# A change to a kernel

A Trainium2 kernel in Tile. Each change is traced through the code before it is run; then its result is given, and at the end why.

## The inputs

From the reference program:

~~~python
kernel_name = 'mk_adj_ffn_d2_adj_256_031f82'
~~~

The reference program's inputs, by name, type and shape:

~~~text
x: float32 [32, 512, 256]
adj: int32 [32, 512, 512]
L0_gnn_W: float32 [4, 256, 64]
L0_gnn_a_src: float32 [4, 5, 64]
L0_gnn_a_dst: float32 [4, 5, 64]
L0_gnn_bias: float32 [4, 64]
L0_gnn_ln_gamma: float32 [4, 64]
L0_gnn_ln_beta: float32 [4, 64]
L0_ffn_W_in: float32 [256, 1160]
L0_ffn_conv_w: float32 [640, 4]
L0_ffn_conv_b: float32 [640]
L0_ffn_dt_bias: float32 [8]
L0_ffn_A_log: float32 [8]
L0_ffn_D: float32 [8]
L0_ffn_norm_w: float32 [512]
L0_ffn_W_out: float32 [512, 256]
L0_ffn_W_lin: float32 [256, 256]
L0_ffn_b_lin: float32 [256]
L1_gnn_W: float32 [256, 256]
L1_gnn_a: float32 [512]
L1_ffn_W_ih: float32 [1024, 256]
L1_ffn_W_hh: float32 [1024, 256]
L1_ffn_b_ih: float32 [1024]
L1_ffn_b_hh: float32 [1024]
L1_ffn_W_lin: float32 [2, 256]
L1_ffn_b_lin: float32 [2]
L1_ffn_fw_att: float32 [1, 256]
L1_ffn_bw_att: float32 [1, 256]
~~~

## The kernel

This version passes the check below. Parts that the changes do not touch are left out, as marked.

~~~python
import itertools
from contextlib import ExitStack
import concourse.bass as bass
import concourse.tile as tile
from concourse import mybir
from concourse.masks import make_identity
from concourse._compat import with_exitstack
F32 = mybir.dt.float32
I32 = mybir.dt.int32
BF16 = mybir.dt.bfloat16
U8 = mybir.dt.uint8
AF = mybir.ActivationFunctionType
ALU = mybir.AluOpType
AX = mybir.AxisListType
PSUM = bass.MemoryType.PSUM
DRAM = bass.MemoryType.DRAM
P = 128
N = 512
NT = N // P
D = 256
DK = D // P
H0, HO, T0 = 4, 64, 5
DI, DS, NH, HD = 512, 64, 8, 64
NC = DI // P
DIN = 2 * DI + 2 * DS + NH
# ... lines 26 to 31 stand in the diff
CH = 16
class Consts:
    pass
def setup_consts(nc, const):
    c = Consts()
    c.ident = const.tile([P, P], F32, name="ident")
    make_identity(nc, c.ident)
    c.mhalf = const.tile([P, 16], F32, name="mhalf")
    nc.gpsimd.memset(c.mhalf, -0.5)
    return c
def rstd_of(nc, small, c, var, n, eps, scale=1.0):
    ve = small.tile([P, n], F32, tag=f"ve{n}", name="ve")
    nc.gpsimd.tensor_scalar(ve, var, scale, eps, ALU.mult, ALU.add)
    rs = small.tile([P, n], F32, tag=f"rs{n}", name="rs")
    nc.gpsimd.tensor_tensor(rs, ve, c.mhalf[:, :n], ALU.pow)
    return rs
def layernorm(nc, small, c, dst, src, n):
    st = small.tile([P, n, 6], F32, tag=f"bnst{n}", name="bnst")
    mv = small.tile([P, n, 2], F32, tag=f"bnmv{n}", name="bnmv")
    for i in range(n):
        nc.vector.bn_stats(st[:, i, :], src[:, i, :])
        nc.vector.bn_aggr(mv[:, i, :], st[:, i, :])
    rs = rstd_of(nc, small, c, mv[:, :, 1], n, LN_EPS)
    for i in range(n):
        nc.vector.tensor_scalar(
            dst[:, i, :], src[:, i, :], mv[:, i, 0:1], rs[:, i : i + 1], ALU.subtract, ALU.mult
        )
def layers_per_batch(ctx, tc, c, a, X3, odd=None):
    nc = tc.nc
# ... lines 61 to 69 stand in the diff
        t = (pool or wp).tile([P, src.shape[0] // P, cols], F32, name=name)
        nc.sync.dma_start(out=t, in_=src.rearrange("(k p) c -> p k c", p=P))
        return t
    def load_row(src, name):
# ... lines 74 to 87 stand in the diff
    w0t = load_k(a.w0t, D, "w0t", wset)
    asrc = load_k(a.asrc, T0, "asrc", wset)
    adst = load_k(a.adst, T0, "adst", wset)
    bias0 = load_row(a.bias0, "bias0")
    gamma = load_row(a.gamma, "gamma")
    beta = load_row(a.beta, "beta")
    win = load_k(a.win, DIN, "win")
# ... lines 95 to 98 left out
    dcol = load_k(a.dcol, 1, "dcol")
    normw = load_k(a.normw, 1, "normw", wset)
    woutt = load_k(a.woutt, DI, "woutt", wset)
# ... lines 102 to 143 left out
    else:
# ... lines 145 to 151 left out
        ):
            for half in range(2):
                pw = score_weights0(vec, half, f"pwa{n}_{half}")
                for k in range(DK):
                    for to, f in places:
                        nc.vector.tensor_scalar(
                            sw0[:, k, to : to + H0].rearrange("p (j two) -> p j two", two=2)[:, :, half],
# ... lines 159 to 164 left out
        sgn0 = wp.tile([3 * H0, 1], F32, name="sgn0")
        nc.vector.memset(sgn0, 1.0)
        nc.vector.memset(sgn0[: 2 * H0], -1.0)
        sgn1 = wp.tile([3, 1], F32, name="sgn1")
        nc.vector.memset(sgn1, 1.0)
        nc.vector.memset(sgn1[:2], -1.0)
        neg1 = wp.tile([P, 1], F32, name="neg1")
# ... lines 172 to 184 stand in the diff
    nc.vector.tensor_scalar(convw, convw, 0.5, None, ALU.mult)
    nc.vector.tensor_scalar(convb, convb, 0.5, None, ALU.mult)
    aneg = wp.tile([P, NH], F32, name="aneg")
    nc.scalar.activation(aneg, alog, AF.Exp)
    nc.vector.tensor_scalar(aneg, aneg, -1.0, None, ALU.mult)
    wc = wp.tile([P, NC, D], F32, name="wc")
    for cc in range(NC):
        pw = bank(f"pwc{cc}")
        for k in range(DK):
            nc.tensor.matmul(
                pw[:, :D], woutt[:, k, cc * P : (cc + 1) * P], wlin[:, k, :],
                start=(k == 0), stop=(k == DK - 1),
            )
        nc.vector.tensor_scalar(wc[:, cc, :], pw[:, :D], normw[:, cc, :], None, ALU.mult)
    setup.close()
    io = ctx.enter_context(tc.tile_pool(name="io", bufs=2))
    one = ctx.enter_context(tc.tile_pool(name="one", bufs=1))
    two = ctx.enter_context(tc.tile_pool(name="two", bufs=2))
    def transposed(src, tag, name, pool):
        dst = one.tile([P, DK, N], F32, tag=tag, name=name)
        for k in range(DK):
            pt = bank(f"p{name}_{k}", pool)
# ... lines 207 to 223 left out
    def scores(w, msk, pbc, bias, pool, name):
        for it in range(NT):
            pw = bank(f"pw{name}_{it}", pool)
            nc.scalar.activation(pw, pbc, AF.Identity, bias=bias(it))
            nc.vector.copy_predicated(w[:, it, :], msk[:, it, :], pw)
    def softmax_T(w, wT, slope, sums, pool, name):
        mx = small.tile([P, NT], F32, tag=f"mx{slope}", name=f"mx{name}")
        for it in range(NT):
# ... lines 232 to 239 left out
        for it in range(NT):
# ... lines 241 to 244 left out
            pt = bank(f"pT{name}_{it}", pool)
# ... lines 246 to 252 left out
    def after0(b, state, x, o, hn):
        of = o.rearrange("p i d -> p (i d)")
# ... lines 255 to 259 left out
        mean = small.tile([P, G], F32, tag="mean", name=f"mean{b}")
        nc.vector.tensor_reduce(mean, og, AX.X, ALU.add)
        nc.vector.tensor_scalar(mean, mean, 1.0 / HO, None, ALU.mult)
        nc.vector.tensor_tensor(og, og, mean.unsqueeze(2).to_broadcast([P, G, HO]), ALU.subtract)
        yield
        sq = two.tile([P, NT, D], F32, tag="rowa", name=f"sq{b}")
        nc.scalar.activation(sq, o, AF.Square)
        vs = small.tile([P, G], F32, tag="vs", name=f"vs{b}")
        nc.vector.tensor_reduce(vs, sq.rearrange("p i (h e) -> p (i h) e", h=H0), AX.X, ALU.add)
        rs = rstd_of(nc, small, c, vs, G, 1e-6, scale=1.0 / HO)
        nc.vector.tensor_tensor(og, og, rs.unsqueeze(2).to_broadcast([P, G, HO]), ALU.mult)
        nc.gpsimd.tensor_tensor(o, o, gamma.unsqueeze(1).to_broadcast([P, NT, D]), ALU.mult)
        nc.gpsimd.tensor_tensor(x, x, o, ALU.add)
# ... lines 273 to 279 stand in the diff
        xn = two.tile([P, NT, D], F32, tag="rowa", name=f"xn{b}")
        layernorm(nc, small, c, xn, x, NT)
        nc.gpsimd.tensor_tensor(x, x, beta.unsqueeze(1).to_broadcast([P, NT, D]), ALU.add)
        msk = one.tile([P, T0 + 1, NT, N], U8, tag="msk", name=f"msk{b}")
        for t in range(T0 + 1):
            nc.vector.tensor_scalar(msk[:, t], adj, float(t), None, ALU.is_equal)
        msk1 = two.tile([P, NT, N], U8, tag="msk1", bufs=3, name=f"msk1_{b}")
        nc.vector.tensor_scalar(msk1, adj, 0.0, None, ALU.is_gt)
        yield
        xT = transposed(xn, "xT", f"xT{b}", psa)
        hn = one.tile([P, NT, D], F32, tag="hn", name=f"hn{b}")
        project(hn, xT, w0, f"hn{b}", psa)
        yield
        ed = one.tile([P, N], F32, tag="ed", name=f"ed{b}")
        esn = one.tile([P, NT, H0 * T0], F32, tag="esn", name=f"esn{b}")
# ... lines 295 to 299 left out
        for it in range(NT):
            for k in range(DK):
                nc.tensor.matmul(
                    pes[:, it * P : (it + 1) * P], xT[:, k, it * P : (it + 1) * P], was[:, k, :],
                    start=(k == 0), stop=(k == DK - 1),
                )
        nc.scalar.copy(esn, pes.rearrange("p (i r) -> p i r", i=NT)[:, :, : H0 * T0])
        yield
        sums = small.tile([P, H0, NT], F32, tag="sums", name=f"sums{b}")
        avT = two.tile([P, 2, N], F32, tag="rowa", name=f"avT{b}")
        for h in range(H0):
            w = two.tile([P, NT, N], F32, tag="w", name=f"w{b}_{h}")
            nc.vector.tensor_scalar(w, msk[:, 0], NEG, None, ALU.mult)
            for t in range(T0):
                r = T0 * h + t
                pbc = bank(f"pbe{b}_{r}", psa)
                nc.tensor.matmul(
                    pbc, c.ident[:, r : r + 1].to_broadcast([P, P]), ed, start=True, stop=True
                )
                scores(w, msk[:, t + 1], pbc, lambda it: esn[:, it, r : r + 1], psw, f"{b}_{r}")
                yield
            wT = two.tile([P, NT, N], F32, tag="wT", name=f"wT{b}_{h}")
            yield from softmax_T(w, wT, 0.01, sums[:, h, :], psa, f"{b}_{h}")
            r0 = (h % 2) * HO
            pa = bank(f"pav{b}_{h}", psa)
            for j in range(NT):
                nc.tensor.matmul(
                    pa[r0 : r0 + HO, :], hn[:, j, h * HO : (h + 1) * HO], wT[:, j, :],
                    start=(j == 0), stop=(j == NT - 1),
                )
            nc.scalar.copy(avT[r0 : r0 + HO, h // 2, :], pa[r0 : r0 + HO, :])
            yield
        rinv = small.tile([P, NT, H0], F32, tag="rinv", name=f"rinv{b}")
        nc.vector.reciprocal(rinv, sums.rearrange("p h i -> p i h"))
        o = two.tile([P, NT, D], F32, tag="rowa", name=f"o{b}")
        for j in range(NT // 2):
            pt = bank(f"pavT{b}_{j}", psa)
# ... lines 337 to 353 left out
    def exponents(gT, sw, sgn, most, n, tag, name):
        pr = bank(f"pr{name}", psa)
        for k in range(DK):
            nc.tensor.matmul(pr[: 32 + 4 * n], sw[:, k, :], gT[:, k, :], start=(k == 0), stop=(k == DK - 1))
        nc.vector.tensor_reduce(most, pr[32 : 32 + 4 * n], AX.X, ALU.max)
        mx = small.tile([3 * n, 1], F32, tag=f"mx{tag}", name=f"mx{name}")
        nc.vector.tensor_tensor(mx, most[: 3 * n], sgn, ALU.mult)
        rows = one.tile([3 * n, N], F32, tag=f"rows{tag}", name=f"rows{name}")
        nc.scalar.activation(rows, pr[: 3 * n], AF.Exp, bias=mx)
        pc = bank(f"pc{name}", psa)
        for j in range(NT):
            nc.tensor.transpose(
                pc[:, j * 2 * n : (j + 1) * 2 * n], rows[: 2 * n, j * P : (j + 1) * P], c.ident[: 2 * n, : 2 * n]
            )
        cols = small.tile([P, NT, 2 * n], F32, tag=f"cols{tag}", name=f"cols{name}")
        nc.vector.tensor_copy(cols.rearrange("p j r -> p (j r)"), pc[:, : NT * 2 * n])
        return rows, cols
    def weighted(rows, cols, n, h, adjT, name):
        pb = bank(f"pb{name}", psw)
        r = 2 * n + h
        nc.tensor.matmul(pb, c.ident[: 3 * n, r : r + 1].to_broadcast([3 * n, P]), rows, start=True, stop=True)
        w = two.tile([P, NT, N], F32, tag="w", name=f"w{name}")
        for j in range(NT):
            u = two.tile([P, N], F32, tag="u", name=f"u{name}_{j}")
            nc.scalar.activation(u, pb, AF.Relu, bias=neg1, scale=cols[:, j, h : h + 1])
# ... lines 379 to 385 stand in the diff
        xn = two.tile([P, NT, D], F32, tag="rowa", name=f"xn{b}")
        layernorm(nc, small, c, xn, x, NT)
        nc.gpsimd.tensor_tensor(x, x, beta.unsqueeze(1).to_broadcast([P, NT, D]), ALU.add)
        msk = one.tile([P, NT, N], BF16, tag="msk", name=f"msk{b}")
        nc.vector.tensor_scalar(msk, adj, 1.0, None, ALU.is_equal)
        sq = two.tile([P, NT, N], BF16, tag="w", name=f"sqa{b}")
        nc.scalar.activation(sq, adj, AF.Square, bias=neghalf, accum_out=chk[:, b : b + 1])
        yield
        xT = transposed(xn, "xT", f"xT{b}", psa)
# ... lines 395 to 401 stand in the diff
                nc.tensor.matmul(
                    pm[:, i * P : (i + 1) * P], msk[:, i, j * P : (j + 1) * P], identb, start=True, stop=True
                )
            nc.scalar.copy(adjT[:, j, :], pm)
            if j % 2:
                yield
        hn = one.tile([P, NT, D], F32, tag="hn", name=f"hn{b}")
        hb = one.tile([P, NT, H0, HO + 1], F32, tag="hb", name=f"hb{b}")
        for j in range(NT // 2):
            pp = bank(f"phn{b}_{j}", psa)
            for i in range(2):
                it = 2 * j + i
                for k in range(DK):
                    nc.tensor.matmul(
                        pp[:, i * D : (i + 1) * D], xT[:, k, it * P : (it + 1) * P], w0[:, k, :],
# ... lines 417 to 454 left out
    def mamba(b, state):
        x = state["x"]
        xm = two.tile([P, NT, D], F32, tag="row", bufs=1, name=f"xm{b}")
# ... lines 458 to 462 left out
        pd = bank(f"pdt{b}")
# ... lines 464 to 475 left out
        ee = small.tile([P, NT, NH], F32, tag="ee", name=f"ee{b}")
        nc.vector.scalar_tensor_tensor(ee, raw, -1.0, raw, ALU.mult, ALU.min)
        nc.scalar.activation(ee, ee, AF.Exp)
        u = small.tile([P, NT, NH], F32, tag="u", name=f"u{b}")
        nc.vector.tensor_scalar(u, ee, 2.0, None, ALU.add)
        nc.vector.reciprocal(u, u)
        nc.vector.tensor_tensor(u, u, ee, ALU.mult)
        u2 = small.tile([P, NT, NH], F32, tag="u2", name=f"u2{b}")
        nc.vector.tensor_tensor(u2, u, u, ALU.mult)
        q = small.tile([P, NT, NH], F32, tag="q", name=f"q{b}")
        nc.vector.tensor_scalar(q, u2, 2.0 / 17, None, ALU.mult)
        for m in (15, 13, 11, 9, 7, 5, 3):
            nc.vector.scalar_tensor_tensor(q, q, 2.0 / m, u2, ALU.add, ALU.mult)
# ... lines 489 to 511 stand in the diff
            for k in range(DK):
                nc.tensor.matmul(
# ... lines 514 to 529 stand in the diff
            nc.scalar.activation(
                acc, pz, AF.Identity, bias=convb[:, cc, :], scale=convw[:, cc, 3:4]
            )
            for k in range(2, -1, -1):
                s = 3 - k
                nc.vector.scalar_tensor_tensor(
                    acc[:, s:], pz[:, : N - s], convw[:, cc, k : k + 1], acc[:, s:], ALU.mult, ALU.add
                )
            nc.scalar.activation(pz, acc, AF.Tanh)
            if cc < NC:
# ... lines 540 to 558 stand in the diff
                nc.tensor.transpose(
                    px[:, cc * P : (cc + 1) * P], xh[:, cc, s * P : (s + 1) * P], c.ident
                )
            nc.vector.tensor_tensor(
                xdt[:, s, :].rearrange("p (h e) -> p h e", h=NH),
                px.rearrange("p (h e) -> p h e", h=NH),
                dt[:, s, :].unsqueeze(2).to_broadcast([P, NH, HD]),
# ... lines 566 to 613 stand in the diff
        yield
        for i in range(NT):
# ... lines 616 to 622 stand in the diff
                x[:, i, :], po[:, :D], rr[:, i : i + 1], x[:, i, :], ALU.mult, ALU.add
            )
        yield
    def after1(b, x, v):
        em = two.tile([P, NT, D], F32, tag="rowa", name=f"em{b}")
        nc.vector.tensor_scalar(em, v, 0.0, None, ALU.min)
        nc.scalar.activation(em, em, AF.Exp)
        vf, ef, xf = (t.rearrange("p i d -> p (i d)") for t in (v, em, x))
        nc.vector.scalar_tensor_tensor(vf, vf, 0.0, ef, ALU.max, ALU.add)
        nc.vector.scalar_tensor_tensor(xf, vf, -1.0, xf, ALU.add, ALU.add)
        nc.sync.dma_start(out=X3[:, b, :].rearrange("(i p) d -> p i d", p=P), in_=x)
        yield
    def attention1(b, state):
        x, msk1 = state["x"], state["msk1"]
        xg = two.tile([P, NT, D], F32, tag="rowa", name=f"xg{b}")
# ... lines 638 to 641 left out
        project(wh, gT, w1, f"wh{b}", psa)
        yield
        pfi = bank(f"pfi{b}")
        for it in range(NT):
# ... lines 646 to 649 left out
                )
        fi = small.tile([P, 2 * NT], F32, tag="fi", name=f"fi{b}")
        nc.vector.tensor_copy(fi, pfi[:, : 2 * NT])
        pfj = bank(f"pfj{b}")
        for k in range(DK):
            nc.tensor.matmul(
                pfj, wa[:, k, 1:2].to_broadcast([P, P]), gT[:, k, :], start=(k == 0), stop=(k == DK - 1)
            )
        w = two.tile([P, NT, N], F32, tag="w", name=f"v{b}")
        nc.vector.tensor_scalar(w, msk1, 1.0, -NEG, ALU.subtract, ALU.mult)
        scores(w, msk1, pfj, lambda it: fi[:, 2 * it : 2 * it + 1], psw, f"v{b}")
        yield
        sum1 = small.tile([P, NT], F32, tag="sum1", name=f"sum1_{b}")
        qT = two.tile([P, NT, N], F32, tag="wT", name=f"qT{b}")
        yield from softmax_T(w, qT, 0.2, sum1, psa, f"v{b}")
        rinv1 = small.tile([P, NT], F32, tag="rinv1", name=f"rinv1_{b}")
        nc.vector.reciprocal(rinv1, sum1)
        v = two.tile([P, NT, D], F32, tag="rowa", name=f"ov{b}")
        for it in range(NT):
            po = bank(f"pov{b}_{it}")
            for j in range(NT):
                nc.tensor.matmul(
                    po[:, :D], qT[:, j, it * P : (it + 1) * P], wh[:, j, :],
                    start=(j == 0), stop=(j == NT - 1),
                )
            nc.vector.tensor_scalar(v[:, it, :], po[:, :D], rinv1[:, it : it + 1], None, ALU.mult)
        yield
        yield from after1(b, x, v)
    def plain1(b, state):
        x, adjT = state["x"], state["adjT"]
# ... lines 680 to 705 left out
        for it in range(NT):
            po = bank(f"pov{b}_{it}", psa)
# ... lines 708 to 737 left out
    if odd is not None:
# ... lines 739 to 746 left out
        nc.vector.tensor_reduce(fine[:, 1:2], chk, AX.X, ALU.min)
        nc.vector.tensor_tensor(fine[:, 0:1], fine[:, 0:1], fine[:, 1:2], ALU.mult)
        for most, n in ((mall0, H0), (mall1, 1)):
            pair = wp.tile([4 * n, n], F32, name=f"pair{n}")
            nc.vector.tensor_tensor(pair, c.ident[: 4 * n, 2 * n : 3 * n], c.ident[: 4 * n, 3 * n : 4 * n], ALU.add)
            pf = bank(f"pmost{n}")
            nc.tensor.matmul(pf[:nb, :n], most, pair, start=True, stop=True)
            low = wp.tile([nb, n], F32, name=f"low{n}")
            nc.vector.tensor_scalar(low, pf[:nb, :n], EXP_MAX, None, ALU.is_le)
            nc.vector.tensor_reduce(fine[:nb, 1:2], low, AX.X, ALU.min)
            nc.vector.tensor_tensor(fine[:, 0:1], fine[:, 0:1], fine[:, 1:2], ALU.mult)
        pf = bank("pfine")
        nc.tensor.matmul(pf[:1, :1], fine[:, 0:1], ones[:, 0:1], start=True, stop=True)
        nc.vector.tensor_scalar(odd, pf[:1, :1], P - 0.5, None, ALU.is_lt)
def recurrence(ctx, tc, c, a, X3, out):
# ... lines 762 to 768 stand in the diff
    ch = ctx.enter_context(tc.tile_pool(name="rc", bufs=2))
    small = ctx.enter_context(tc.tile_pool(name="rsm", bufs=2))
    psg = ctx.enter_context(tc.tile_pool(name="psg", bufs=3, space=PSUM))
    psx = ctx.enter_context(tc.tile_pool(name="psx", bufs=2, space=PSUM))
    wih = wp.tile([P, DK, Q, W], F32, name="wih")
    whh = wp.tile([P, DK, Q, W], F32, name="whh")
    bg = wp.tile([P, Q, W], F32, name="bg")
    bg2 = ch.tile([P, Q, W], F32, tag="x3", name="bg2")
    nc.vector.memset(wih[:, :, :, 4 * J :], 0.0)
    nc.vector.memset(whh[:, :, :, 4 * J :], 0.0)
    nc.vector.memset(bg, 0.0)
    nc.vector.memset(bg2, 0.0)
    order = (1, 0, 3, 2)
    for n, g in enumerate(order):
# ... lines 783 to 818 left out
    one = wp.tile([P, GB], F32, name="one")
# ... lines 820 to 833 left out
    NX = CH // 4
    def normalised(t0, out_):
        mv = small.tile([P, NX, 2], F32, tag="mv", name=f"mv{t0}")
        rs = [None]
        xs = []
        for n in range(NX):
            xt = xp_.tile([P, D], F32, tag=f"xt{n}", name=f"xt{t0}_{n}")
            nc.sync.dma_start(out=xt, in_=X3[t0 + 4 * n : t0 + 4 * n + 4].rearrange("t b d -> (t b) d"))
            xs.append(xt)
        def stats(n):
            bs = small.tile([P, 6], F32, tag="bs", name=f"bs{t0}_{n}")
            nc.vector.bn_stats(bs, xs[n])
            nc.vector.bn_aggr(mv[:, n, :], bs)
            if n == NX - 1:
                rs[0] = rstd_of(nc, small, c, mv[:, :, 1], NX, LN_EPS)
        def norm(n):
            nc.vector.tensor_scalar(
                xs[n], xs[n], mv[:, n, 0:1], rs[0][:, n : n + 1], ALU.subtract, ALU.mult
            )
        def turn(n):
            pt = psx.tile([P, DK, P], F32, tag="px", name=f"pxt{t0}_{n}")
# ... lines 855 to 866 stand in the diff
            nc.sync.dma_start(
                out=x3[q * GB : (q + 1) * GB],
                in_=X3[t0 : t0 + CH, :, q * J : (q + 1) * J].rearrange("t b j -> b t j"),
            )
        todo = []
        n = CH // 2
        for s in (slice(0, n), slice(n, CH)):
            r = R[:, t0 + s.start : t0 + s.stop, :]
            pf = pp[:, s.start : s.stop, :]
            pb = pp[:, s.start + 1 : s.stop + 1, :]
            m = gh[:, s, :]
            bc = [P, n, J]
            def one_(r=r, s=s):
                nc.vector.tensor_tensor(r, x3[:, s, :], hh[:, s, :], ALU.add)
            def two_(m=m, pf=pf):
                nc.vector.tensor_tensor(m, pf, fw.unsqueeze(1).to_broadcast(bc), ALU.mult)
            def three(r=r, m=m):
                nc.vector.tensor_tensor(r, r, m, ALU.add)
            def four(m=m, pb=pb):
                nc.vector.tensor_tensor(m, pb, bw.unsqueeze(1).to_broadcast(bc), ALU.mult)
            def five(r=r, m=m):
# ... lines 888 to 921 stand in the diff
        for t in range(T + 1):
            s = t % CH
            last = t == T
            if s == 0 and not last:
                t0 = t
                hh_was, gh_was, pp_was = hh, gh, pp
                hh = ch.tile([P, CH, J], F32, tag="hh", name=f"hh{t0}")
                gh = ch.tile([P, CH, J], F32, tag="gh", name=f"gh{t0}")
# ... lines 930 to 965 stand in the diff
                z = z2
            if t:
# ... lines 968 to 982 stand in the diff
        nc.vector.tensor_tensor(tot, pp[:, CH, :], bw, ALU.mult)
        step = min(32, T)
        for i, t0 in enumerate(range(0, T, step)):
            r = R[:, t0 : t0 + step, :]
            nc.vector.tensor_tensor(r, r, tot.unsqueeze(1).to_broadcast([P, step, J]), ALU.add)
            for q in range(Q):
                nc.sync.dma_start(
                    out=out[:, t0 : t0 + step, q * J : (q + 1) * J], in_=r[q * GB : (q + 1) * GB]
# ... lines 991 to 994 left out
def kernel_body(ctx: ExitStack, tc: tile.TileContext, a, out):
    nc = tc.nc
    nb = a.x.shape[0]
    const = ctx.enter_context(tc.tile_pool(name="const", bufs=1))
# ... lines 999 to 1001 left out
    odd = const.tile([1, 1], I32, name="odd")
# ... lines 1003 to 1069 left out
~~~

## The check

Each version is built for the chip and then run in the instruction-level simulator with its race detector on. The run must end, and the outputs must be finite and agree with the reference within bounds. A version can fail by a data race, a semaphore race, a deadlock, NaN or inf, wrong values, a read of memory that it has not written, or a refusal by the build. The simulator fills memory that was never written with NaN and refuses most reads of bytes that still belong to an earlier tile. Tile gives a tile its slot at its first write; tiles of one tag take their slots in the order in which the code first writes them, while other ready work may be reordered; a deadlock over slots is found when the kernel is built. The race detector takes semaphore waits and drains, with what follows from them, as order. Queue order serves between TensorE's matmuls and transposes, except in the row-tile case below; on another engine it does not order a compute instruction's write after an earlier compute instruction's read, whatever the distance. It also counts as data races, when nothing orders them, two engines on one PSUM bank and 32-partition quadrant, reads included; two matmuls from different row tiles of one tiling mode into one bank and quadrant; and two Pool instructions in which different Q7 cores both read or both write the same 16 partitions, the cores being counted from each operand's start partition. A wait on an engine's compute instruction covers its earlier compute instructions. Most reads of SBUF or PSUM bytes last written under another tensor's name are refused, padding included.

## Change 1, to the kernel above

~~~diff
--- before.py
+++ after.py
@@ -26,6 +26,7 @@
 NEG = -1.0e9
 LN_EPS = 1e-5
 MIN_F32 = -3.0e38
+LOW = -1.0e30
 TINY, HUGE = 1.0e-25, 1.0e37
 EXP_MAX = 80.0
 GB = 32
@@ -61,9 +62,9 @@
     nb = a.x.shape[0]
     wp = ctx.enter_context(tc.tile_pool(name="wp", bufs=1))
     small = ctx.enter_context(tc.tile_pool(name="small", bufs=3))
-    psw = ctx.enter_context(tc.tile_pool(name="psw", bufs=2 if odd is not None else 3, space=PSUM))
-    psa = ctx.enter_context(tc.tile_pool(name="psa", bufs=3 if odd is not None else 2, space=PSUM))
-    psr = ctx.enter_context(tc.tile_pool(name="psr", bufs=3, space=PSUM))
+    psw = ctx.enter_context(tc.tile_pool(name="psw", bufs=2, space=PSUM))
+    psa = ctx.enter_context(tc.tile_pool(name="psa", bufs=2, space=PSUM))
+    psr = ctx.enter_context(tc.tile_pool(name="psr", bufs=4, space=PSUM))
     def bank(name, pool=psr):
         return pool.tile([P, 512], F32, tag="bank", name=name)
     def load_k(src, cols, name, pool=None):
@@ -74,14 +75,36 @@
         t = wp.tile([P, src.shape[1]], F32, name=name)
         nc.sync.dma_start(out=t, in_=src.to_broadcast([P, src.shape[1]]))
         return t
-    tri = wp.tile([P, 512], F32, name="tri")
-    nc.gpsimd.memset(tri, 1.0)
-    nc.gpsimd.affine_select(
-        tri, tri, pattern=[[1, 512]], base=0, channel_multiplier=-1,
-        compare_op=ALU.is_ge, fill=0.0,
-    )
+    tri = wp.tile([P, P], F32, name="tri")
+    late = wp.tile([P, P], F32, name="late")
     ones = wp.tile([P, P], F32, name="ones")
     nc.gpsimd.memset(ones, 1.0)
+    nc.gpsimd.affine_select(
+        tri, ones, pattern=[[1, P]], base=0, channel_multiplier=-1, compare_op=ALU.is_ge, fill=0.0,
+    )
+    nc.vector.tensor_tensor(late, ones, tri, ALU.subtract)
+    masked = wp.tile([P, P], BF16, name="masked")
+    nc.vector.tensor_scalar(masked, late, LOW, None, ALU.mult)
+    identb = wp.tile([P, P], BF16, name="identb")
+    nc.vector.tensor_copy(identb, c.ident)
+    lane = wp.tile([P, 32], F32, name="lane")
+    nc.vector.tensor_reduce(lane, c.ident.rearrange("p (i k) -> p k i", k=32), AX.X, ALU.add)
+    low = wp.tile([P, 1], F32, name="low")
+    high = wp.tile([P, 1], F32, name="high")
+    nhigh = wp.tile([P, 1], F32, name="nhigh")
+    nc.vector.tensor_reduce(low, lane[:, :NH], AX.X, ALU.add)
+    nc.vector.tensor_reduce(high, lane[:, NH : 2 * NH], AX.X, ALU.add)
+    nc.vector.tensor_scalar(nhigh, high, -1.0, None, ALU.mult)
+    ofhead = wp.tile([P, NH], F32, name="ofhead")
+    nc.vector.tensor_tensor(ofhead, lane[:, :NH], lane[:, NH : 2 * NH], ALU.add)
+    ofpair = wp.tile([P, NC], F32, name="ofpair")
+    nc.vector.tensor_reduce(ofpair, lane[:, :NH].rearrange("p (c two) -> p c two", two=2), AX.X, ALU.add)
+    odd_ = wp.tile([P, 2], F32, name="odd_")
+    nc.vector.tensor_reduce(odd_, lane[:, :NH].rearrange("p (c two) -> p two c", two=2), AX.X, ALU.add)
+    halves = wp.tile([P, 2, DS], F32, name="halves")
+    nc.vector.tensor_copy(halves, odd_.unsqueeze(2).to_broadcast([P, 2, DS]))
+    quart = wp.tile([P, 1], F32, name="quart")
+    nc.vector.tensor_copy(quart, lane[:, 0:1])
     setup = ExitStack()
     wset = setup.enter_context(tc.tile_pool(name="wset", bufs=1))
     w0 = load_k(a.w0, D, "w0")
@@ -172,13 +195,11 @@
         nc.vector.memset(neg1, -1.0)
         neghalf = wp.tile([P, 1], F32, name="neghalf")
         nc.vector.memset(neghalf, -0.5)
-        identb = wp.tile([P, P], BF16, name="identb")
-        nc.vector.tensor_copy(identb, c.ident)
         sall = wp.tile([P, nb, H0 + 1, NT], F32, name="sall")
         chk = wp.tile([P, nb], F32, name="chk")
         mall0 = wp.tile([4 * H0, nb], F32, name="mall0")
         mall1 = wp.tile([4, nb], F32, name="mall1")
-    da = wp.tile([P, NT, P], F32, name="da")
+    da = wp.tile([P, NT, 32], F32, name="da")
     nc.gpsimd.memset(da, 0.0)
     for k in range(DK):
         nc.vector.tensor_scalar(win[:, k, 0:DI], win[:, k, 0:DI], 0.5, None, ALU.mult)
@@ -273,7 +294,7 @@
         state["x"] = x
         yield
     def attention0(b, state):
-        adj = io.tile([P, NT, N], I32, tag="adj", name=f"adj{b}")
+        adj = io.tile([P, NT, N], I32, tag="adj", bufs=1, name=f"adj{b}")
         nc.sync.dma_start(out=adj, in_=a.adj[b].rearrange("(i p) j -> p i j", p=P))
         x = io.tile([P, NT, D], F32, tag="x", bufs=3, name=f"x{b}")
         nc.sync.dma_start(out=x, in_=a.x[b].rearrange("(i p) d -> p i d", p=P))
@@ -379,7 +400,7 @@
             nc.vector.scalar_tensor_tensor(w[:, j, :], u, 1.0, adjT[:, j, :], ALU.add, ALU.mult)
         return w
     def plain0(b, state):
-        adj = io.tile([P, NT, N], I32, tag="adj", name=f"adj{b}")
+        adj = io.tile([P, NT, N], I32, tag="adj", bufs=1, name=f"adj{b}")
         nc.sync.dma_start(out=adj, in_=a.adj[b].rearrange("(i p) j -> p i j", p=P))
         x = io.tile([P, NT, D], F32, tag="x", bufs=3, name=f"x{b}")
         nc.sync.dma_start(out=x, in_=a.x[b].rearrange("(i p) d -> p i d", p=P))
@@ -395,7 +416,7 @@
         yield
         rows, cols = exponents(xT, sw0, sgn0, mall0[:, b : b + 1], H0, "0", f"a{b}")
         yield
-        adjT = two.tile([P, NT, N], BF16, tag="adjT", bufs=3, name=f"adjT{b}")
+        adjT = two.tile([P, NT, N], U8, tag="adjT", bufs=3, name=f"adjT{b}")
         for j in range(NT):
             pm = bank(f"pm{b}_{j}", psa)
             for i in range(NT):
@@ -489,23 +510,35 @@
         nc.vector.scalar_tensor_tensor(q, q, 2.0, u, ALU.add, ALU.mult)
         dt = small.tile([P, NT, NH], F32, tag="dt", name=f"dt{b}")
         nc.vector.scalar_tensor_tensor(dt, raw, 0.0, q, ALU.max, ALU.add)
-        nc.vector.tensor_tensor(da[:, :, :NH], dt, aneg.unsqueeze(1).to_broadcast([P, NT, NH]), ALU.mult)
+        nc.vector.tensor_tensor(
+            da[:, :, : 2 * NH].rearrange("p i (two h) -> p i two h", two=2),
+            dt.unsqueeze(2).to_broadcast([P, NT, 2, NH]),
+            aneg.unsqueeze(1).unsqueeze(1).to_broadcast([P, NT, 2, NH]), ALU.mult,
+        )
         yield
         pcs = bank(f"pcs{b}")
-        for s in range(NT):
-            nc.tensor.matmul(
-                pcs[:, s * P :], da[:, s, :], tri[:, : N - s * P],
-                start=(s == 0), stop=(s == NT - 1),
-            )
-        csT = one.tile([P, N], F32, tag="csT", name=f"csT{b}")
-        nc.scalar.copy(csT, pcs)
-        pcn = bank(f"pcn{b}")
-        for s in range(NT):
-            nc.tensor.transpose(
-                pcn[:, s * NH : (s + 1) * NH], csT[:NH, s * P : (s + 1) * P], c.ident[:NH, :NH]
-            )
-        cs = small.tile([P, NT, NH], F32, tag="cs", name=f"cs{b}")
-        nc.vector.tensor_copy(cs.rearrange("p i h -> p (i h)"), pcn[:, : NT * NH])
+        for i in range(NT):
+            nc.tensor.matmul(pcs[32 * i : 32 * (i + 1), :P], da[:, i, :], tri, start=True, stop=True)
+        lhs = one.tile([P, P], F32, tag="lhs", name=f"lhs{b}")
+        nc.vector.tensor_scalar(lhs, pcs[:, :P], nhigh, low, ALU.mult, ALU.add)
+        rl = one.tile([P, P], F32, tag="rl", name=f"rl{b}")
+        nc.vector.tensor_scalar(rl, pcs[:, :P], low, high, ALU.mult, ALU.add)
+        ec = one.tile([P, P], F32, tag="ec", name=f"ec{b}")
+        nc.scalar.activation(ec, pcs[:, :P], AF.Exp)
+        pdc = bank(f"pdc{b}")
+        nc.tensor.matmul(pdc[:, : NT * NH], late, da[:, :, :NH], start=True, stop=True)
+        nc.tensor.matmul(pdc[:, NT * NH : 2 * NT * NH], ones, da[:, :, :NH], start=True, stop=True)
+        dec = small.tile([P, 2, NT, NH], F32, tag="dec", name=f"dec{b}")
+        nc.scalar.activation(dec.rearrange("p a i h -> p (a i h)"), pdc[:, : 2 * NT * NH], AF.Exp)
+        yield
+        rhs = one.tile([P, NH, P], F32, tag="rhs", name=f"rhs{b}")
+        nc.vector.tensor_tensor(
+            rhs, rl.unsqueeze(1).to_broadcast([P, NH, P]), ofhead.unsqueeze(2).to_broadcast([P, NH, P]), ALU.mult
+        )
+        ecp = one.tile([P, NC, P], F32, tag="ecp", name=f"ecp{b}")
+        nc.gpsimd.tensor_tensor(
+            ecp, ec.unsqueeze(1).to_broadcast([P, NC, P]), ofpair.unsqueeze(2).to_broadcast([P, NC, P]), ALU.mult
+        )
         yield
         def channels(col, name):
             pz = bank(name)
@@ -514,16 +547,16 @@
                     pz, win[:, k, col : col + P], mT[:, k, :], start=(k == 0), stop=(k == DK - 1)
                 )
             return pz
-        zs = two.tile([P, NC, N], F32, tag="wide", bufs=4, name=f"zs{b}")
+        zs = two.tile([P, NC, N], F32, tag="wide", bufs=4 if odd is not None else 3, name=f"zs{b}")
         for cc in range(NC):
             pz = channels(cc * P, f"pz{b}_{cc}")
             th = two.tile([P, N], F32, tag="th", name=f"thz{b}_{cc}")
             nc.scalar.activation(th, pz, AF.Tanh)
             nc.vector.scalar_tensor_tensor(zs[:, cc, :], th, 1.0, pz, ALU.add, ALU.mult)
             yield
-        xh = two.tile([P, NC, N], F32, tag="wide", bufs=4, name=f"xh{b}")
+        xh = two.tile([P, NC, N], F32, tag="wide", bufs=4 if odd is not None else 3, name=f"xh{b}")
         bT = one.tile([DS, N], F32, tag="bT", name=f"bT{b}")
-        cT = one.tile([DS, N], F32, tag="cT", name=f"cT{b}")
+        cT = one.tile([P, N], F32, tag="cT", name=f"cT{b}")
         for cc in range(NC + 1):
             pz = channels(DI + cc * P, f"px{b}_{cc}")
             acc = two.tile([P, N], F32, tag="acc", name=f"acc{b}_{cc}")
@@ -540,19 +573,10 @@
                 nc.vector.scalar_tensor_tensor(xh[:, cc, :], pz, 1.0, acc, ALU.add, ALU.mult)
             else:
                 nc.vector.scalar_tensor_tensor(bT, pz[:DS], 1.0, acc[:DS], ALU.add, ALU.mult)
-                nc.vector.scalar_tensor_tensor(cT, pz[DS:], 1.0, acc[DS:], ALU.add, ALU.mult)
+                nc.vector.scalar_tensor_tensor(cT[:DS], pz[DS:], 1.0, acc[DS:], ALU.add, ALU.mult)
+                nc.vector.scalar_tensor_tensor(cT[DS:], pz[DS:], 1.0, acc[DS:], ALU.add, ALU.mult)
             yield
-        off = [sum(N - j * P for j in range(s)) for s in range(NT + 1)]
-        cb = one.tile([P, off[NT]], F32, tag="cb", name=f"cb{b}")
-        for s in range(NT):
-            pb = bank(f"pcb{b}_{s}")
-            n = N - s * P
-            nc.tensor.matmul(
-                pb[:, :n], bT[:, s * P : (s + 1) * P], cT[:, s * P :], start=True, stop=True
-            )
-            nc.vector.tensor_tensor(cb[:, off[s] : off[s + 1]], pb[:, :n], tri[:, :n], ALU.mult)
-        yield
-        xdt = two.tile([P, NT, DI], F32, tag="wide", bufs=4, name=f"xdt{b}")
+        xdt = two.tile([P, NT, DI], F32, tag="wide", bufs=4 if odd is not None else 3, name=f"xdt{b}")
         for s in range(NT):
             px = bank(f"pxd{b}_{s}")
             for cc in range(NC):
@@ -566,48 +590,108 @@
                 ALU.mult,
             )
         yield
-        def decayed(h):
-            pb = bank(f"pbc{b}_{h}")
-            nc.tensor.matmul(pb, c.ident[:, h : h + 1].to_broadcast([P, P]), csT, start=True, stop=True)
-            g = two.tile([P, off[NT]], F32, tag="g", bufs=3, name=f"g{b}_{h}")
-            for s in range(NT):
-                nc.vector.tensor_scalar(
-                    g[:, off[s] : off[s + 1]], pb[:, s * P :], cs[:, s, h : h + 1], 0.0,
-                    ALU.subtract, ALU.min,
-                )
-            nc.scalar.activation(g, g, AF.Exp)
-            nc.gpsimd.tensor_tensor(g, g, cb, ALU.mult)
+        pbn = bank(f"pbn{b}")
+        for i in range(NT - 1):
+            nc.tensor.transpose(pbn[:, i * DS : (i + 1) * DS], bT[:, i * P : (i + 1) * P], c.ident[:DS, :DS])
+        bn = one.tile([P, NT - 1, 2, DS], F32, tag="bn", name=f"bn{b}")
+        nc.scalar.copy(
+            bn, pbn[:, : (NT - 1) * DS].rearrange("p (i n) -> p i n", n=DS).unsqueeze(2).to_broadcast([P, NT - 1, 2, DS])
+        )
+        xdd = one.tile([P, NT - 1, DI], F32, tag="xdd", name=f"xdd{b}")
+        for i in range(NT - 1):
+            nc.gpsimd.tensor_tensor(
+                xdd[:, i, :].rearrange("p (h e) -> p h e", h=NH), xdt[:, i, :].rearrange("p (h e) -> p h e", h=NH),
+                dec[:, 0, i, :].unsqueeze(2).to_broadcast([P, NH, HD]), ALU.mult,
+            )
+        yield
+        came = one.tile([P, NT - 1, DI], F32, tag="came", name=f"came{b}")
+        for i in range(NT - 1):
+            pst = bank(f"pst{b}_{i}")
+            nc.tensor.matmul(pst, bn[:, i].rearrange("p two n -> p (two n)"), xdd[:, i, :], start=True, stop=True)
+            if i == 0:
+                nc.scalar.copy(came[:, 0, :], pst)
+            else:
+                nc.vector.tensor_tensor(
+                    came[:, i, :].rearrange("p (h e) -> p h e", h=NH),
+                    came[:, i - 1, :].rearrange("p (h e) -> p h e", h=NH),
+                    dec[:, 1, i, :].unsqueeze(2).to_broadcast([P, NH, HD]), ALU.mult,
+                )
+                nc.vector.tensor_tensor(came[:, i, :], came[:, i, :], pst, ALU.add)
+            yield
+        ce = one.tile([P, NT - 1, NC, P], F32, tag="ce", name=f"ce{b}")
+        for i in range(1, NT):
+            pe = bank(f"pe{b}_{i}")
+            nc.tensor.matmul(
+                pe, halves[32 * i : 32 * (i + 1)].rearrange("p two n -> p (two n)"),
+                ecp[32 * i : 32 * (i + 1)].rearrange("p c l -> p (c l)"), start=True, stop=True,
+            )
+            nc.vector.tensor_tensor(
+                ce[:, i - 1], pe.rearrange("p (c l) -> p c l", c=NC),
+                cT[:, i * P : (i + 1) * P].unsqueeze(1).to_broadcast([P, NC, P]), ALU.mult,
+            )
+        yield
+        pcb = bank(f"pcb{b}")
+        for i in range(NT):
+            nc.tensor.matmul(
+                pcb[:, i * P : (i + 1) * P], bT[:, i * P : (i + 1) * P], cT[:DS, i * P : (i + 1) * P],
+                start=True, stop=True,
+            )
+        def decayed(cc):
+            g = two.tile([P, NT, 2, P], F32, tag="g", name=f"g{b}_{cc}")
+            pds = [bank(f"pd{b}_{cc}_{j}") for j in range(NT // 2)]
+            for pd in pds:
+                nc.tensor.matmul(pd, identb, masked.unsqueeze(1).to_broadcast([P, 4, P]), start=True, stop=False)
+            for i in (0, 2, 1, 3):
+                n = (i % 2) * 2 * P
+                nc.tensor.matmul(
+                    pds[i // 2][:, n : n + 2 * P], lhs[32 * i : 32 * (i + 1)],
+                    rhs[32 * i : 32 * (i + 1), 2 * cc : 2 * cc + 2, :].rearrange("p h l -> p (h l)"),
+                    start=False, stop=(i % 2 == 1),
+                )
+            for j, pd in enumerate(pds):
+                nc.scalar.activation(g[:, 2 * j : 2 * j + 2].rearrange("p i h l -> p (i h l)"), pd, AF.Exp)
+            nc.vector.tensor_tensor(
+                g, g, pcb.rearrange("p (i l) -> p i l", i=NT).unsqueeze(2).to_broadcast([P, NT, 2, P]), ALU.mult
+            )
             return g
-        yT = two.tile([P, NC, N], F32, tag="wide", bufs=4, name=f"yT{b}")
-        ahead = [decayed(h) for h in range(2)]
+        ahead = [decayed(0)]
         yield
         for cc in range(NC):
+            if cc + 1 < NC:
+                ahead.append(decayed(cc + 1))
+                yield
+            g = ahead.pop(0)
             py = bank(f"py{b}_{cc}")
-            for i in range(2):
-                h = 2 * cc + i
-                if h + 2 < NH:
-                    ahead.append(decayed(h + 2))
-                g = ahead.pop(0)
-                for s in range(NT):
+            for i in range(NT):
+                for k in range(2):
+                    h = 2 * cc + k
                     nc.tensor.matmul(
-                        py[i * HD : (i + 1) * HD, s * P :],
-                        xdt[:, s, h * HD : (h + 1) * HD], g[:, off[s] : off[s + 1]],
-                        start=(s == 0), stop=(s == NT - 1),
+                        py[k * HD : (k + 1) * HD, i * P : (i + 1) * P],
+                        xdt[:, i, h * HD : (h + 1) * HD], g[:, i, k, :],
+                        start=(i == 0), stop=(i == 0),
                     )
-                yield
-            y = yT[:, cc, :]
-            nc.vector.scalar_tensor_tensor(y, xh[:, cc, :], dcol[:, cc, :], py, ALU.mult, ALU.add)
+            for i in range(1, NT):
+                for k in range(2):
+                    h = 2 * cc + k
+                    nc.tensor.matmul(
+                        py[k * HD : (k + 1) * HD, i * P : (i + 1) * P],
+                        came[k * DS : (k + 1) * DS, i - 1, h * HD : (h + 1) * HD], ce[k * DS : (k + 1) * DS, i - 1, cc, :],
+                        start=False, stop=True,
+                    )
+            yield
+            y = xh[:, cc, :]
+            nc.vector.scalar_tensor_tensor(y, y, dcol[:, cc, :], py, ALU.mult, ALU.add)
             nc.gpsimd.tensor_tensor(y, y, zs[:, cc, :], ALU.mult)
             nc.scalar.activation(zs[:, cc, :], y, AF.Square)
         yield
         pss = bank(f"pss{b}")
         for cc in range(NC):
-            nc.tensor.matmul(pss, ones, zs[:, cc, :], start=(cc == 0), stop=(cc == NC - 1))
-        ssr = small.tile([1, N], F32, tag="ssr", name=f"ssr{b}", bufs=1)
-        nc.scalar.copy(ssr, pss[0:1, :])
-        pst = bank(f"pst{b}")
+            nc.tensor.matmul(pss[32 * cc : 32 * (cc + 1), :], ones[:, :32], zs[:, cc, :], start=True, stop=True)
+        ssr = one.tile([P, N], F32, tag="ssr", name=f"ssr{b}")
+        nc.scalar.copy(ssr, pss)
+        pst = bank(f"psc{b}")
         for i in range(NT):
-            nc.tensor.transpose(pst[:, i : i + 1], ssr[:, i * P : (i + 1) * P], c.ident[:1, :1])
+            nc.tensor.matmul(pst[:, i : i + 1], ssr[:, i * P : (i + 1) * P], quart, start=True, stop=True)
         ssc = small.tile([P, NT], F32, tag="ssc", name=f"ssc{b}")
         nc.vector.tensor_copy(ssc, pst[:, :NT])
         rr = rstd_of(nc, small, c, ssc, NT, 1e-5, scale=1.0 / DI)
@@ -616,7 +700,7 @@
             po = bank(f"po{b}_{i}")
             for cc in range(NC):
                 nc.tensor.matmul(
-                    po[:, :D], yT[:, cc, i * P : (i + 1) * P], wc[:, cc, :],
+                    po[:, :D], xh[:, cc, i * P : (i + 1) * P], wc[:, cc, :],
                     start=(cc == 0), stop=(cc == NC - 1),
                 )
             nc.vector.scalar_tensor_tensor(
@@ -762,7 +846,8 @@
     nc = tc.nc
     T = X3.shape[0]
     Q, J = 4, 64
-    W = 4 * J + 2
+    WA, WB = 3 * J, J + 2
+    W = WA + WB
     wp = ctx.enter_context(tc.tile_pool(name="rw", bufs=1))
     xp_ = ctx.enter_context(tc.tile_pool(name="rx", bufs=2))
     st = ctx.enter_context(tc.tile_pool(name="rs", bufs=3))
@@ -855,12 +940,9 @@
             for k in range(DK):
                 nc.tensor.transpose(pt[:, k, :], xs[n][:, k * P : (k + 1) * P], c.ident)
             xT = xp_.tile([P, DK, P], F32, tag=f"xT{n}", name=f"xTr{t0}_{n}")
-            nc.scalar.copy(xT, pt)
             out_[n] = xT
-        return (
-            [lambda n=n: stats(n) for n in range(NX)],
-            [lambda n=n: (norm(n), turn(n)) for n in range(NX)],
-        )
+            return lambda: nc.scalar.copy(xT, pt)
+        return tuple([lambda f=f, n=n: f(n) for n in range(NX)] for f in (stats, norm, turn))
     def results(t0, hh, gh, pp):
         x3 = ch.tile([P, CH, J], F32, tag="x3", name=f"x3_{t0}")
         for q in range(Q):
@@ -888,34 +970,40 @@
                 nc.vector.tensor_tensor(r, r, m, ALU.subtract)
             todo += [one_, two_, three, four, five]
         return todo
+    PARTS = ((0, WA, "pga"), (WA, W, "pgb"))
+    def opened(t):
+        pg = [psg.tile([P, e - s], F32, tag=tag, name=f"{tag}{t}") for s, e, tag in PARTS]
+        for (s, e, _), p in zip(PARTS, pg):
+            for q in range(Q):
+                nc.tensor.matmul(p[q * GB : (q + 1) * GB, :], one, bg[:, q, s:e], start=True, stop=False)
+        return pg
+    def add_to(pg, x, w, stop):
+        for (s, e, _), p in zip(PARTS, pg):
+            for k in range(DK):
+                for q in range(Q):
+                    nc.tensor.matmul(
+                        p[q * GB : (q + 1) * GB, :], x[:, k, :], w[:, k, q, s:e],
+                        start=False, stop=(stop and k == DK - 1),
+                    )
     def x_part(t, xT):
-        pg = psg.tile([P, W], F32, tag="pg", name=f"pg{t}")
-        for q in range(Q):
-            nc.tensor.matmul(pg[q * GB : (q + 1) * GB, :], one, bg[:, q, :], start=True, stop=False)
+        pg = opened(t)
         r = (t % 4) * GB
-        for k in range(DK):
-            for q in range(Q):
-                nc.tensor.matmul(
-                    pg[q * GB : (q + 1) * GB, :], xT[:, k, r : r + GB], wih[:, k, q, :],
-                    start=False, stop=(t == 0 and k == DK - 1),
-                )
+        add_to(pg, xT[:, :, r : r + GB], wih, t == 0)
         return pg
-    def h_part(pg, h):
-        for k in range(DK):
-            for q in range(Q):
-                nc.tensor.matmul(
-                    pg[q * GB : (q + 1) * GB, :], h[:, k, :], whh[:, k, q, :],
-                    start=False, stop=(k == DK - 1),
-                )
+    def blocks(z, n):
+        return bass.AP(tensor=z.tensor, offset=z.offset, ap=[list(z.ap[0]), [n * J, 2], [1, J]])
     with tc.manual_schedule(engines={mybir.EngineType.PE, mybir.EngineType.DVE, mybir.EngineType.Activation}):
         xT = [None] * NX
-        for f in itertools.chain(*normalised(0, xT)):
+        stats, norms, turns = normalised(0, xT)
+        for f in stats + norms:
             f()
+        for f in turns:
+            f()()
         nxt = [None] * NX
-        extra = []
+        extra, turning = [], {}
         pg = x_part(0, xT[0])
         z = st.tile([P, 5 * J], F32, tag="z", name="z0")
-        nc.vector.memset(z[:, 2 * J : 3 * J], 0.0)
+        nc.vector.memset(z[:, :J], 0.0)
         pp = ch.tile([P, CH + 1, J], F32, tag="pp", name="pp0")
         nc.vector.memset(pp[:, 0, :], 0.0)
         h = hh = gh = None
@@ -930,36 +1018,35 @@
                 if t:
                     xT, nxt = nxt, [None] * NX
                     pp = ch.tile([P, CH + 1, J], F32, tag="pp", name=f"pp{t0}")
-                assert not extra
-                stats, norms = normalised(t0 + CH, nxt) if t0 + CH < T else ([], [])
+                assert not extra and not turning
+                stats, norms, turns = normalised(t0 + CH, nxt) if t0 + CH < T else ([], [], [])
                 more = results(t0 - CH, hh_was, gh_was, pp_was) if t else []
-                extra = stats + more[:2]
-                extra += [
-                    (lambda fs=fs: [f() for f in fs])
-                    for fs in itertools.zip_longest(norms, more[2:6], fillvalue=lambda: None)
-                ]
-                extra += more[6:]
+                both = [lambda fs=norms[n : n + 2]: [f() for f in fs] for n in range(0, len(norms), 2)]
+                extra = stats + more[:3] + both[:1] + more[3:4] + both[1:] + more[4:]
+                turning = {CH - NX - 1 + n: f for n, f in enumerate(turns)}
             if last:
-                pg = psg.tile([P, W], F32, tag="pg", name="pg_last")
-                for q in range(Q):
-                    nc.tensor.matmul(pg[q * GB : (q + 1) * GB, :], one, bg[:, q, :], start=True, stop=False)
+                pg = opened("last")
             if t:
-                h_part(pg, h)
-            pg_now = pg
+                add_to(pg, h, whh, True)
+            pga, pgb = pg
             if not last:
                 if t + 1 < T:
                     pg = x_part(t + 1, (xT if s + 1 < CH else nxt)[(s + 1) % CH // 4])
-                nc.scalar.activation(
-                    bass.AP(tensor=z.tensor, offset=z.offset, ap=[list(z.ap[0]), [3 * J, 2], [1, 2 * J]]),
-                    pg_now[:, : 4 * J].rearrange("p (a b) -> p a b", a=2), AF.Tanh,
-                )
+                turned = turning.pop(s)() if s in turning else None
+                nc.scalar.activation(z[:, J : 4 * J], pga, AF.Tanh)
+                nc.scalar.activation(z[:, 4 * J :], pgb[:, :J], AF.Tanh)
                 ab = st.tile([P, 2 * J], F32, tag="ab", name=f"ab{t}")
-                nc.vector.scalar_tensor_tensor(ab, z[:, : 2 * J], 1.0, z[:, 2 * J : 4 * J], ALU.add, ALU.mult)
+                nc.vector.scalar_tensor_tensor(
+                    ab.rearrange("p (a b) -> p a b", a=2), z[:, J : 3 * J].rearrange("p (a b) -> p a b", a=2),
+                    1.0, blocks(z, 3), ALU.add, ALU.mult,
+                )
                 z2 = st.tile([P, 5 * J], F32, tag="z", name=f"z{t + 1}")
-                cell = z2[:, 2 * J : 3 * J]
+                cell = z2[:, :J]
                 nc.vector.scalar_tensor_tensor(cell, ab[:, :J], 0.5, ab[:, J:], ALU.mult, ALU.add)
                 tc_ = st.tile([P, J], F32, tag="tc", name=f"tc{t}")
                 nc.scalar.activation(tc_, cell, AF.Tanh, scale=0.5)
+                if turned:
+                    turned()
                 nc.vector.scalar_tensor_tensor(hh[:, s, :], z[:, 4 * J :], 1.0, tc_, ALU.add, ALU.mult)
                 h = st.tile([P, DK, GB], F32, tag="h", name=f"h{t}")
                 nc.vector.transpose(h.rearrange("p k b -> p (k b)"), hh[:, s, :])
@@ -968,15 +1055,15 @@
                 i = (t - 1) % CH
                 g_, p_, h_ = (gh_was, pp_was, hh_was) if s == 0 and not last else (gh, pp, hh)
                 nc.vector.scalar_tensor_tensor(
-                    g_[:, i, :], pg_now[:, 4 * J : 4 * J + 1].to_broadcast([P, J]), 0.0, h_[:, i, :],
+                    g_[:, i, :], pgb[:, J : J + 1].to_broadcast([P, J]), 0.0, h_[:, i, :],
                     ALU.is_gt, ALU.mult,
                 )
                 nc.vector.tensor_tensor(p_[:, i + 1, :], p_[:, i, :], g_[:, i, :], ALU.add)
                 if s == 0 and not last:
                     nc.vector.tensor_copy(pp[:, 0, :], p_[:, CH, :])
-            if extra and s > 0:
+            if extra:
                 extra.pop(0)()
-        assert not extra
+        assert not extra and not turning
         for f in results(T - CH, hh, gh, pp):
             f()
         tot = wp.tile([P, J], F32, name="tot")
~~~

### Trace

1. Hunks in order.
- `LOW` is added.
- PSUM pools become psw 2, psa 2, psr 4, which is 8 banks as before.
- `tri` shrinks to [P,P]. New constants: `late, masked, identb, lane, low, high, nhigh, ofhead, ofpair, odd_, halves, quart`.
- `identb` is hoisted and `da` becomes [P,NT,32].
- `adj` gets bufs=1 in both places, and `adjT` becomes U8.
- mamba cumsum: `pcs` by quadrant, `lhs, rl, ec, pdc, dec, rhs, ecp`.
- `wide` has 4 or 3 bufs, and `cT` is [P,N], written twice.
- `cb` is removed. New are `pbn, bn, xdd, came, pst, ce, pe, pcb`, a row-tiled `decayed`, new `py` groups, and `y` in place in `xh`.
- `pss` by quadrant, `ssr` [P,N], `quart` matmuls.
- recurrence: the gates are split into tags `pga`, `pgb`, the `turn` copy is deferred, and `z` gets a new layout.

2. Recurrence PSUM. `psg` has bufs=3 and two tags, giving 6 banks. `psx` tag `px` adds 2, which makes 8. That fits if the earlier pools are closed. Those lines are left out.

3. Cumsum. Quadrant i of `pcs` holds chunk i: rows 0-7 and 8-15 both hold cs[h,l], and rows 16-31 are 0 from `memset(da, 0.0)`.
- `lhs` = pcs·(−high)+low, so rows 0-7 are 1 and rows 8-15 are −cs.
- `rl` rows 0-7 are cs and rows 8-15 are 1.
- `rhs` masks by `ofhead`, so the product at [s,(h,l)] is cs[h,l]−cs[h,s].
- `late[p,j]` is 1 for p>j, so `masked[s,l]` is LOW for s>l and Exp gives 0. LOW is finite in bf16.
- `lhs`, `rl` (VectorE) and `ec` (ScalarE) read one tile `pcs`, and Tile serialises two engines on a bank within a tensor.

4. State. `dec[:,0]` at partition s is exp of the sum over p>s, and `dec[:,1]` is the chunk total. `came[i]` = `came[i-1]`·total(i) + state(i), which is the state entering chunk i+1. `pe[(two n),(c l)]` sums over rows p<8 with parity `two` and pair c, giving exp(cs[2c+two,l]). `ce` multiplies that by C. `came[k*DS:.., i-1]` pairs with `ce[k*DS:.., i-1, cc]` for chunk i, so the indices agree.

5. Slots of psr (4). `pcb` stays live through every `decayed`. `decayed` takes 2 more banks, freed by the Exp, and `py` takes the fourth. Tag `g` has 2 slots. At cc=1, `decayed(2)` needs the slot of g0, whose readers (`py` of cc=0) were traced earlier. Tag `wide` holds `zs, xh, xdt` now that `yT` is gone, so 3 suffices for one mamba. How the generators of different batches interleave is left out. If `attention1` takes psr banks, they are short-lived.

6. Row tiles in `decayed`. `lhs[32*i:32*(i+1)]` has K=32 and sits in row tile 32i. The output is 128 partitions of `pds[i // 2]`. In order (0,2,1,3):
- i=0: bank 0, columns 0:256, row tile 0.
- i=2: bank 1, columns 0:256, row tile 64.
- i=1: bank 0, columns 256:512, row tile 32.
- i=3: bank 1, columns 256:512, row tile 96.

Tiles 0 and 32 write bank 0 on all four quadrants, both in 32-row mode, and tiles 64 and 96 write bank 1. The Trainium skill, "PSUM — Partial Sum Buffer", states that different row tiles cannot use one bank at once, that software must synchronise them, and that a different address in the same bank and quadrant still collides.

7. What could order i=0 before i=1? They write disjoint columns of the same tile. Their inputs `lhs` and `rhs` were finished long before. The only instruction between them is the i=2 matmul, in another row tile of the same mode, and it can overlap both. Tile gives two TensorE instructions queue order only, and the check does not accept that across row tiles. The first reader of `pds[0]` is the Exp, which needs all four matmuls. No printed line puts a wait or drain there. The reordering to (0,2,1,3) spaces the pair apart but does not order it. This is a bank conflict on the first call, `decayed(0)` of batch 0.

8. Second `py` loop. k=0 uses row tile 0 (K=64) and output partitions 0:64. k=1 uses row tile 64 and output partitions 64:128. These are different row tiles in one bank but in different quadrants, which the check's rule does not count.

9. Written bits of `py`. At i=0, `start=True` clears the bank on quadrants 0-1 (k=0) and 2-3 (k=1). At i=1..3, `start=False` lands on cleared columns and overwrites, and the second loop then adds. The values are right. `stop=(i == 0)` followed by start-less matmuls could meet a builder check, which cannot be judged from the printed lines.

10. Earlier row-tiled work. `pe` for i=1..3 uses row tiles 32, 64, 96, each in its own `bank(...)` tile. Reuse of a slot waits for the VectorE reader. `pcb` matmuls all use row tile 0 with K=64. `pbn` transposes all use row tile 0.

11. Operand legality.
- `cT[DS:]` and `cT[:DS]` read `pz[DS:]` (PSUM) and `acc[DS:]` (SBUF), which is one input per memory.
- `g` times `pcb` has one PSUM input.
- The Pool operations `ecp` and `xdd` touch SBUF only and start at partition 0.
- `nc.scalar.copy(adjT[:, j, :], pm)` writes 0/1 values to U8 in SBUF. The use in `weighted` is on VectorE. Any use of `adjT` in `plain1` is in left-out lines.
- `bn` reads only columns :192 of `pbn`, all of which are written.

12. Norm. `pss` quadrant cc holds 32 copies of the sum for cc, and all 128 partitions are written before `ssr` copies them. `quart` picks partitions 0, 32, 64, 96, which gives the total over cc.

13. Recurrence layout.
- `z` is [cell, pga 3J, pgb J], and `blocks(z, 3)` selects the cell and z[3J:4J].
- With `order = (1, 0, 3, 2)`, f·c and i·g need f, i, g in `pga` and o in `pgb`. The loop that places the gates is left out, so this is not settled here.
- `extra` has 4+3+1+1+1+6 = 16 items over s=0..15. The norms run at s=7 and s=9.
- Turns run at s=11..14. `nxt[0]` is first read at s=15, after its deferred copy.

14. SBUF. `one` gains rhs 4, ecp 2, bn 1.5, xdd 6, came 6, ce 6, lhs/rl/ec 1.5 and ssr 2 KiB. It loses `cb` 5 and `csT` 2. `g` falls from 15 to 8 KiB and `adj` loses 8. The total cannot be formed from the printed lines.

15. Weighing. The fault that the printed lines show is in steps 6-7: matmuls from row tiles 0 and 32 write `pds[0]` with nothing but queue order between them. It arises on every schedule in the first mamba, before any output is compared. A build refusal over space or accumulation flags would come earlier, but no printed line establishes one. The forecast is a data race by PSUM bank conflict.

Verdict before the run: it fails with a data race (chance of passing: 24 in 100).

### Result

The version failed with a data race.

~~~text
PsumBankConflict: PSUM bank conflict (core 0): PE WRITE(pd0_0_0_1030) and the earlier PE WRITE(pd0_0_0_1030) both use PSUM bank 5, partitions 0-31, and nothing orders them: the earlier instruction is PE instruction #344 and engine PE is only synchronized with PE instructions through #335. PSUM collision: two Tensor Engine matmuls from different row tiles (stationary operands at SBUF partitions 0 and 32, tiling mode 32x128) write the same PSUM bank quadrant (partitions 0-127 and 0-127) without ordering. The PE array runs different row tiles of one tiling mode concurrently; on trn2 this is NRT error 1004 (PSUM_COLLISION) at 4 or more fp32 columns per matmul and silently wrong sums at 1-2 columns.
Prior Instruction I-1034 :  PE Matmult out=[dt.float32@pd0_0_0_1030_set:[[512, 128], [1, 256]]] in=[dt.float32@rhs0_737_set:[[1024, 32], [1, 256]], dt.float32@lhs0_710_set:[[128, 32], [1, 128]]] start_tensor_calc=False stop_tensor_calc=False tile_size=(32, 128) tile_position=(0, 0) 
Current Instruction I-1036 :  PE Matmult out=[dt.float32@pd0_0_0_1030_set+256:[[512, 128], [1, 256]]] in=[dt.float32@rhs0_737_set+32768:[[1024, 32], [1, 256]], dt.float32@lhs0_710_set+4096:[[128, 32], [1, 128]]] start_tensor_calc=False stop_tensor_calc=True tile_size=(32, 128) tile_position=(32, 0)  update:S[PE_49]+=7
~~~

## Trying a fix

Steps 6 and 7 found this fault. Instruction I-1034 is the i=0 matmul and I-1036 the i=1 matmul of `decayed(0)`: stationary partitions 0 and 32, mode 32x128, both in pd0_0_0, bank 5. PE was synchronized only through #335, and the earlier write is #344. A single row tile per bank is needed.

~~~diff
--- before.py
+++ after.py
@@ -96,4 +96,10 @@
     nc.vector.tensor_reduce(high, lane[:, NH : 2 * NH], AX.X, ALU.add)
     nc.vector.tensor_scalar(nhigh, high, -1.0, None, ALU.mult)
+    chunkq = wp.tile([P, NT], F32, name="chunkq")
+    nc.vector.tensor_reduce(chunkq, c.ident.rearrange("p (i k) -> p i k", k=32), AX.X, ALU.add)
+    lowq = wp.tile([P, NT], F32, name="lowq")
+    nc.vector.tensor_scalar(lowq, chunkq, low, None, ALU.mult)
+    nhighq = wp.tile([P, NT], F32, name="nhighq")
+    nc.vector.tensor_scalar(nhighq, chunkq, nhigh, None, ALU.mult)
     ofhead = wp.tile([P, NH], F32, name="ofhead")
     nc.vector.tensor_tensor(ofhead, lane[:, :NH], lane[:, NH : 2 * NH], ALU.add)
@@ -520,6 +526,9 @@
         for i in range(NT):
             nc.tensor.matmul(pcs[32 * i : 32 * (i + 1), :P], da[:, i, :], tri, start=True, stop=True)
-        lhs = one.tile([P, P], F32, tag="lhs", name=f"lhs{b}")
-        nc.vector.tensor_scalar(lhs, pcs[:, :P], nhigh, low, ALU.mult, ALU.add)
+        lhs = one.tile([P, NT, P], F32, tag="ssr", name=f"lhs{b}")
+        for i in range(NT):
+            nc.vector.tensor_scalar(
+                lhs[:, i, :], pcs[:, :P], nhighq[:, i : i + 1], lowq[:, i : i + 1], ALU.mult, ALU.add
+            )
         rl = one.tile([P, P], F32, tag="rl", name=f"rl{b}")
         nc.vector.tensor_scalar(rl, pcs[:, :P], low, high, ALU.mult, ALU.add)
@@ -645,6 +654,6 @@
                 n = (i % 2) * 2 * P
                 nc.tensor.matmul(
-                    pds[i // 2][:, n : n + 2 * P], lhs[32 * i : 32 * (i + 1)],
-                    rhs[32 * i : 32 * (i + 1), 2 * cc : 2 * cc + 2, :].rearrange("p h l -> p (h l)"),
+                    pds[i // 2][:, n : n + 2 * P], lhs[:, i, :],
+                    rhs[:, 2 * cc : 2 * cc + 2, :].rearrange("p h l -> p (h l)"),
                     start=False, stop=(i % 2 == 1),
                 )
~~~

All matmuls into `pds` now contract over 128 partitions, so no row tiles remain there and queue order serves. `lhs[:, i, :]` is zero outside quadrant i, so the sums stay the same. `lhs` grows to 2 KiB but shares the slot of `ssr`, written after the last `decayed`, so only 96 bytes of constants, padding included, are added beside 512 bytes saved. The main risks are a later fault in the unreached recurrence and a slot wait if mambas interleave. Chance of passing: 72 in 100.

The patched version stopped with an error in the simulator.

~~~text
RuntimeError: I-1065: start=False matmul into py0_0_1062 outside an open accumulation group in that PSUM bank (none started, already stopped, or the data belongs to another group): missing start=True?
~~~

### A second try, on top of the first

The first fault is gone and another that it hid now shows. I-1065 is a matmul with `start=False` into py0_0, outside an open accumulation group. In the first `py` loop, `start=(i == 0), stop=(i == 0)` makes both heads start and stop their groups at i=0. The i=1 pass then writes columns 128:256 with `start=False` after that stop, and the second loop adds with `start=False` too. Step 9 left this open as a possible check; the line of the change that sets it off is that `start`/`stop` pair. A repair has to give each column block of each head a group of its own: a starting matmul, then for i above 0 its `came` term closing it, before the next start clears the written bits of those quadrants. Their data stays. `decayed` already opens the whole bank and closes it on the second chunk.

~~~diff
--- before.py
+++ after.py
@@ -672,20 +672,18 @@
             g = ahead.pop(0)
             py = bank(f"py{b}_{cc}")
-            for i in range(NT):
-                for k in range(2):
-                    h = 2 * cc + k
+            for k in range(2):
+                h = 2 * cc + k
+                for i in range(NT):
                     nc.tensor.matmul(
                         py[k * HD : (k + 1) * HD, i * P : (i + 1) * P],
                         xdt[:, i, h * HD : (h + 1) * HD], g[:, i, k, :],
-                        start=(i == 0), stop=(i == 0),
+                        start=True, stop=(i == 0),
                     )
-            for i in range(1, NT):
-                for k in range(2):
-                    h = 2 * cc + k
-                    nc.tensor.matmul(
-                        py[k * HD : (k + 1) * HD, i * P : (i + 1) * P],
-                        came[k * DS : (k + 1) * DS, i - 1, h * HD : (h + 1) * HD], ce[k * DS : (k + 1) * DS, i - 1, cc, :],
-                        start=False, stop=True,
-                    )
+                    if i:
+                        nc.tensor.matmul(
+                            py[k * HD : (k + 1) * HD, i * P : (i + 1) * P],
+                            came[k * DS : (k + 1) * DS, i - 1, h * HD : (h + 1) * HD], ce[k * DS : (k + 1) * DS, i - 1, cc, :],
+                            start=False, stop=True,
+                        )
             yield
             y = xh[:, cc, :]
~~~

Every group in `py` now opens and closes on the same columns before the next one starts, and a later start clears bits only, so finished blocks keep their values. Head k=1 mixes full-height matmuls with row tile 64, but those are different tiling modes and only row tile 64 occurs in its quadrants. The remaining risks are a fault further on, in the norm or the recurrence, which no run has yet reached, or a collision rule stricter than stated. Chance of passing: 77 in 100.

The patched version passed the check.

The passing run confirms that neither the bank conflict nor the flag refusal remains; it was not run on a chip. The first repair cures the bank conflict. The second only meets the simulator's rule over groups, since the refused flags would have given the same sums on a chip. Together they give up the 32-row tiling in `decayed` and the back-to-back pairing of row tiles 0 and 64 in `py`. "A single row tile per bank is needed" is too strict: a wait between the two tiles would also serve. Nor does a repair of the flags have to give each column block a group of its own: one full-height matmul with a zero operand could open the whole bank of `py`, as the `masked` matmul opens that of `pds`. The `lhs` slot shared with `ssr` was not tested alone.

## Why change 1 failed

The deciding rule stands in the Trainium skill, "PSUM — Partial Sum Buffer": different row tiles may not write one bank and quadrant at once unless software orders them. Before the change, `decayed` wrote its bank with one full-height matmul, so queue order served. A chip would be harmed: that page reports error 1004 at 4 or more fp32 columns per matmul, and these write 256.

The second fault was a rule of the simulator: in this kernel, as the message puts it, a `start=False` matmul needs an open accumulation group in its bank. The same page has a chip overwrite where the written bit is clear and add where it is set. The refused flags would therefore have given the right sums there, as step 9 argued, and that refusal alone shows no harm on a chip.

The trace in hindsight. Steps 6 and 7 decided the first failure. One detail of step 7 is false: the Exp of `pds[0]` does not need all four matmuls of the loop, only the `masked` matmul, i=0 and i=1. The conclusion stands, since that Exp still comes after the colliding pair.

Step 9 raised the right doubt about `stop=(i == 0)`, but the refusal came from the simulator, not the builder. Step 15 weighed a refusal over flags only as one by the build, which would have come first; the simulator's refusal showed only once the bank conflict was gone. The build's acceptance settles the doubts of steps 2, 5 and 14 over banks, slots and SBUF. Step 8 holds in the passing version too, though it no longer issues the two row tiles of `py` back to back.

Steps 2, 5, 11 and 13 rested partly on left-out lines. The first two runs stopped before any comparison. The patched version agreed with the reference and leaves the cumsum, state and recurrence arithmetic of steps 3, 4 and 13 unchanged, except that `lhs` is zero outside its own quadrant, so that arithmetic is borne out for the inputs of the check. The schedule in step 13 holds only for the chunks between the first and the last: in the first, `more` is empty, so `extra` has 6 items and the norms run at s=4 and s=5; in the last, `stats` and `norms` are empty, so it has 10.

To carry over. When a change slices the stationary operand at different start partitions to pack small-K matmuls, list the bank and quadrants each row tile writes. Unless a wait or an explicit drain orders them, two row tiles of one mode on the same bank and quadrant can collide even on disjoint columns, and issuing another matmul of that mode between them orders nothing. Then follow the `start` and `stop` flags: this simulator can refuse a `start=False` matmul after its group has stopped, even where the written bits would give the right sum.
